# A change to a kernel

A Trainium2 kernel in raw Bass. Each change is traced through the code before it is run; then its result is given, and at the end why.

## The inputs

From the reference program:

~~~python
kernel_name = 'mk_decoder_preln_d1_seqx_r8_6795c0'
~~~

The reference program's inputs, by name, type and shape:

~~~text
x: float32 [128, 64, 128]
ctx_1024: float32 [128, 64, 128]
mask_BxS2_if1: int32 [128, 64]
L0_attn_Wq: float32 [128, 128]
L0_attn_Wk: float32 [128, 128]
L0_attn_Wv: float32 [128, 128]
L0_attn_Wo: float32 [128, 128]
L0_ffn_ln_scale: float32 [128]
L0_ffn_ln_bias: float32 [128]
L0_ffn_gate_w: float32 [8, 128]
L0_ffn_Wg: float32 [8, 128, 256]
L0_ffn_Wu: float32 [8, 128, 256]
L0_ffn_Wd: float32 [8, 256, 128]
L0_ffn_sWg: float32 [128, 256]
L0_ffn_sWu: float32 [128, 256]
L0_ffn_sWd: float32 [256, 128]
~~~

## The kernel

This version passes the check below. Parts that the changes do not touch are left out, as marked.

~~~python
import numpy as np
import concourse.bass as bass
from concourse import mybir
from contextlib import ExitStack
F32 = mybir.dt.float32
BF16 = mybir.dt.bfloat16
F32R = mybir.dt.float32r
I32 = mybir.dt.int32
ALU = mybir.AluOpType
ACT = mybir.ActivationFunctionType
AX = mybir.AxisListType.X
P = 128
SEQS, T, D = 128, 64, 128
TOKENS = SEQS * T
H, DH = 16, 8
HALF = DH // 2
# ... lines 17 to 19 left out
GS = GT * P // T
GN = GT * P
R, C = 8, 2
NP = GS // 2
RH = R // 2
PN = 2 * R * T
TQ = T // 2
QUARTERS = [(s, q) for s in range(2) for q in (0, TQ)]
E9 = DH + 1
SHARED_FROM = GROUPS + 2
BEHIND = 4
RING = 4
E, INTER, TOP = 8, 256, 2
CH = INTER // P
LN_EPS, DEN_EPS, TOP_EPS = 1e-5, 1e-6, 1e-5
SCALE = DH ** -0.5
# ... lines 36 to 40 left out
ROW = D + 2
# ... lines 42 to 46 left out
TILE_BITS = 7
C_STEPS = 21
X_FIRST = 4 * GT
B_LOADS = 4
# ... lines 51 to 57 stand in the diff
def shape_constants():
    c = np.zeros((P, CONST_N), np.float32)
    def part(name):
        return c[:, CONST_AT[name]:CONST_AT[name] + CONST[name]]
    p = np.arange(P)
    part("ident")[:] = np.eye(P)
    part("late")[:] = np.where((p % T)[:, None] < np.arange(T)[None, :], NEVER, 0.0)
    inv = np.float32(10000.0) ** (-np.arange(HALF, dtype=np.float32) / np.float32(HALF))
    ang = (p % T).astype(np.float32)[:, None] * inv[None, :].astype(np.float32)
# ... lines 67 to 73 stand in the diff
    part("region")[:] = np.arange(E)[None, :] * REGION
    n = np.arange(GT * TOP)
    part("place")[:] = p[:, None] + (n // TOP * P + n % TOP * TOKENS)[None, :]
    part("upto")[:] = np.tril(np.ones((E, E))).reshape(1, -1)
    part("tile")[:] = np.arange(TILE_MAX)[None, :]
    return c
def on(g):
    return not isinstance(g, int) or 0 <= g < GROUPS
def since(g, first):
    return not isinstance(g, int) or g >= first
def decoder_block(nc, x, ctx, mask, wq, wk, wv, wo, ln_scale, ln_bias, gate_w, wg, wu, wd, swg, swu, swd,
                  consts, out):
    routed = nc.dram_tensor("routed", [E * REGION + SPARE * P, ROW], F32, kind="Internal").ap()
    mixed = nc.dram_tensor("mixed", [TOP * TOKENS, D], F32, kind="Internal").ap()
    with ExitStack() as stack:
        def sb(name, shape, dt=F32):
            room_of[name] = -(-nc.sbuf_base // SB_ALIGN) * SB_ALIGN
            return stack.enter_context(nc.sbuf_tensor(name, shape, dt))
# ... lines 92 to 94 left out
        pair_x = stack.enter_context(nc.psum_tensor("pair_x", [P, PN], F32))
        pair_y = stack.enter_context(nc.psum_tensor("pair_y", [P, PN], F32))
        banks = [pair[:, n * 512:(n + 1) * 512] for pair in (pair_x, pair_y) for n in range(2)]\
            + [stack.enter_context(nc.psum_tensor(f"bank{n}", [P, 512], F32)) for n in range(4, 8)]
        A_O, B_O, FRONT0, FRONT1 = 4, 5, 6, 7
        S_UP, S_O = ((0, 1), (2, 3)), (4, 5)
        F_UP, F_HT, F_X, F_O = (0, 1, 2), (3, 4), 6, (5, 7)
        X = sb("X", [P, TILES, D])
        xfT = sb("xfT", [P, TOKENS])
        con = sb("con", [P, CONST_N])
        wqkvT = sb("wqkvT", [P, 3 * D])
        woT = sb("woT", [P, D])
# ... lines 107 to 109 left out
        shared_up_w = sb("shared_up_w", [P, 2, INTER])
        shared_down_w = sb("shared_down_w", [P, CH, D])
        shares = sb("shares", [P, P], BF16)
        before = sb("before", [P, P], BF16)
        ones = sb("ones", [P, P], BF16)
        never = sb("never", [P, C, T], BF16)
        query = sb("query", [P, T], BF16)
        minus_half = sb("minus_half", [P, GT])
# ... lines 118 to 125 stand in the diff
        a_nm = sb("a_nm", [P, GT])
        a_xn = sb("a_xn", [P, GT, D])
        a_xnT = sb("a_xnT", [P, GN])
        qk = sb("qk", [P, GT * 2 * D])
# ... lines 130 to 138 stand in the diff
        a_rec = sb("a_rec", [P, 2, R * C])
        a_y = sb("a_y", [P, GT, D])
        a_yT = sb("a_yT", [P, GN])
        b_stat = sb("b_stat", [P, GT, 6])
# ... lines 143 to 145 left out
        b_xn = sb("b_xn", [P, GT, D])
        ctxP = sb("ctxP", [P, GT, D])
        ctxD = sb("ctxD", [P, GS, D])
        maskB = sb("maskB", [P, GN], I32)
        ctxT = sb("ctxT", [P, 2, GN])
        bias = sb("bias", [P, 2, GN], BF16)
        Kblk = sb("Kblk", [P, RING, 2, RH, T])
        Cblk = sb("Cblk", [P, 2, GS, 2, C, RH // 2, 2, E9])
        mx = sb("mx", [P, 2, 2 * R])
        Ex = sb("Ex", [P, 2, 2, 2, RH, T])
        ExT = sb("ExT", [P, 2, 2, R // 2, C, T])
        b_rec = sb("b_rec", [P, 2, R * C])
# ... lines 158 to 182 left out
        t_end = sb("t_end", [1, E])
        t_ge = Kblk[0:1].rearrange("p m s r n -> p (m s r n)")[:, 0:TILE_MAX * E].rearrange("p (n e) -> p n e", e=E)
        t_e = sb("t_e", [1, TILE_MAX])
        t_st = sb("t_st", [1, TILE_MAX])
# ... lines 187 to 196 stand in the diff
        wup_lo = in_room_of("KQ", "wup_lo", [P, E, 2, INTER], F32R)
        f_x = in_room_of("ExT", "f_x", [P, UNROLL, ROW], F32)
        f_xT_hi = in_room_of("phi", "f_xT_hi", [P, 3, P], F32R)
        f_xT_lo = in_room_of("qT", "f_xT_lo", [P, 3, P], F32R)
        s_x_hi = in_room_of("qk", "s_x_hi", [P, 2, GN], F32R)
        s_x_lo = in_room_of("rot", "s_x_lo", [P, 2, GN], F32R)
        shared_up_hi = in_room_of("a_xn", "shared_up_hi", [P, 2, INTER], F32R)
        shared_up_lo = in_room_of("a_xnT", "shared_up_lo", [P, 2, INTER], F32R)
        f_sg, f_h, f_hT = (room[:, n * 3 * INTER:(n + 1) * 3 * INTER].rearrange("p (m i) -> p m i", i=INTER)
                           for room, n in ((qk[:, :], 0), (rot[:, :], 0), (Am[:].rearrange("p m i s r n -> p (m i s r n)"), 0)))
        f_y = in_room_of("Ex", "f_y", [P, UNROLL, D], F32)
        y_in = Cblk[:].rearrange("p m b i c r q e -> p (m b i c r q e)")
# ... lines 209 to 215 stand in the diff
            c_ps c_posd c_hitd c_atd c_read c_idxd c_tick c_sc0 c_sc1
            t_ch t_done t_spare t_padded
            s_xh s_xl s_up s_si s_hd s_dn s_ac
            f_xT_ps f_xTd f_xTl w_hi w_lo f_up f_si f_hd f_hT_ps f_hTd f_dn f_yd
            y_ad y_sum y_st""".split()
        S = {n: stack.enter_context(nc.semaphore(n)) for n in names}
# ... lines 222 to 256 left out
        def _(sp):
# ... lines 258 to 265 left out
            def load_ctx(j):
                sp.dma_start(ctxP[:, :, :], ctx_p[:, group(j), :]).then_inc(S["b_in"], 16)
                for half in range(2):
                    sp.dma_start(ctxD[half * T:(half + 1) * T, :, :],
                                 ctx_v[:, bass.ds(j * GS, GS), :]).then_inc(S["b_in"], 16)
                sp.dma_start(maskB[:, :], mask[bass.ds(j * GS, GS), :].rearrange("b k -> (b k)")
                             .rearrange("(o n) -> o n", o=1).to_broadcast([P, GN])).then_inc(S["b_in"], 16)
# ... lines 273 to 276 left out
            sp.dma_start(shared_down_w[:, :, :], swd.rearrange("(c i) d -> i c d", c=CH)).then_inc(S["s_in"], 16)
# ... lines 278 to 282 left out
            with sp.Fori(1, GROUPS) as j:
# ... lines 284 to 286 left out
                sp.wait_ge(S["b_bi"], j)
                sp.wait_ge(S["b_cTd"], j)
                load_ctx(j)
            sp.wait_ge(S["a_s"], NP * GROUPS)
            sp.wait_ge(S["b_s"], NP * GROUPS)
            for n, w in enumerate((wg, wu)):
                sp.dma_start(wup[:, :, n, :], w.rearrange("e d i -> d e i")).then_inc(S["ffw_in"], 16)
# ... lines 294 to 328 left out
        def _(pe):
# ... lines 330 to 333 left out
            pe.transpose(banks[1][:, 0:E], b_xn[0:E, 0, :], ident[0:E, 0:E]).then_inc(S["set_ps"], 1)
            pe.wait_ge(S["set_z"], 1)
            pe.wait_ge(S["set_d"], SET_DVE)
            pe.matmul(banks[1][:, E:2 * E], rot[:, 0:P], rot[:, P:P + E], start=True, stop=True).then_inc(S["set_ps2"], 1)
            pe.wait_ge(S["set_cp"], 2)
            def a_norm_T(f, d):
# ... lines 340 to 342 left out
                elif since(f, 1):
                    pe.wait_ge(S["a_ph"], 2 * f)
                for t in range(GT):
                    ins = pe.transpose(banks[FRONT0][:, t * P:(t + 1) * P], a_xn[:, t, :], ident)
                ins.then_inc(S["a_xnT_ps"], 1)
            def a_project(f, h):
                if on(h):
                    pe.wait_ge(S["b_cTd"], h + 1)
                elif f >= 1:
                    pe.wait_ge(S["a_ph"], 2 * f)
                pe.wait_ge(S["a_xnTd"], f + 1)
                for m, bank in enumerate((FRONT1, FRONT0)):
                    for t in range(2):
                        n = 2 * m + t
                        ins = pe.matmul(banks[bank][:, t * 2 * D:(t + 1) * 2 * D], a_xnT[:, n * P:(n + 1) * P],
                                        wqkvT[:, 0:2 * D], start=True, stop=True)
                    ins.then_inc(S["a_qk_ps"], 1)
            def a_project_v(f):
# ... lines 361 to 369 stand in the diff
                v = rot[:, :].rearrange("p (t a d) -> p t a d", t=GT, a=2)
                w = phi[:, :].rearrange("p (t a d) -> p t a d", t=GT, a=2)
                for t in range(GT):
                    out_t = banks[bank][:, t * P:(t + 1) * P]
                    pe.matmul(out_t, v[:, t, a, :], ident, start=True, stop=False, is_transpose=True)
                    ins = pe.matmul(out_t, w[:, t, a, :], ident, start=False, stop=True, is_transpose=True)
                return ins
            def a_q_T(f, h, c):
# ... lines 378 to 381 left out
                elif on(h):
                    pe.wait_ge(S["a_x1"], h + 1)
                else:
                    pe.wait_ge(S["a_vd"], C * f + C)
                turned_T(FRONT1, 0).then_inc(S["a_qT_ps"], 1)
            def a_k_T(f, h, d):
                if on(d):
                    pe.wait_ge(S["c_read"], d + 1)
# ... lines 390 to 399 stand in the diff
                    pe.wait_ge(S["a_am"], NP * a + j)
                for i in range(2):
                    half = slice(i * T, (i + 1) * T)
# ... lines 403 to 415 stand in the diff
                    pe.wait_ge(S["a_yd"], 2 * a + 1)
                elif j == 0:
                    if not since(a, 1):
                        pe.wait_ge(S["set_cp"], 3)
                    pe.wait_ge(S["a_vd"], C * a + C)
                    if since(a, 1):
                        pe.wait_ge(S["a_yd"], 2 * a)
                num = banks[A_O][:, j % 2 * H * E9:(j % 2 + 1) * H * E9]\
                    .rearrange("p (i c r e) -> p i c r e", i=2, c=C, e=E9)
                for r in range(R):
# ... lines 426 to 432 stand in the diff
                if on(f):
                    pe.wait_ge(S["a_qkd"], 2 * f + 2)
                elif on(d):
                    pe.wait_ge(S["c_ch"], C_STEPS * d + 1)
                for t in range(GT):
                    ins = pe.transpose(banks[FRONT0][:, t * P:(t + 1) * P], a_y[:, t, :], ident)
                ins.then_inc(S["a_yT_ps"], 1)
            def a_out(h, f):
                if on(f):
                    pe.wait_ge(S["a_vd"], C * f + C)
                else:
                    pe.wait_ge(S["b_cTd"], h + 1)
                pe.wait_ge(S["a_yTd"], h + 1)
                for t in range(GT):
                    ins = pe.matmul(banks[FRONT1][:, t * D:(t + 1) * D], a_yT[:, t * P:(t + 1) * P], woT[:, :],
                                    start=True, stop=True)
                ins.then_inc(S["a_o"], 1)
# ... lines 450 to 456 stand in the diff
                    ins = pe.transpose(banks[FRONT1][:, b * P:(b + 1) * P], ctxP[:, b, :], ident)
                ins.then_inc(S["b_cT_ps"], 1)
            def b_norm_T(h, f):
                pe.wait_ge(S["b_xnd"], GT * h + GT)
                if on(f):
                    pe.wait_ge(S["a_ph"], 2 * f + 1)
# ... lines 463 to 489 stand in the diff
                    pe.wait_ge(S["a_am"], NP * a + a_j + 1)
                else:
                    pe.wait_ge(S["b_eTd"], NP * b + j)
                for s in range(2):
                    for rp in range(R // 2):
                        ins = pe.transpose(banks[s][:, rp * P:(rp + 1) * P],
                                           Ex[:, j % 2, rp // 2, s, rp % 2 * 2:rp % 2 * 2 + 2, :]
                                           .rearrange("p r n -> p (r n)"), ident)
                ins.then_inc(S["b_eT_ps"], 1)
            def b_values(b, j, par):
                pe.wait_ge(S["b_eTd"], NP * b + j + 1)
                if j == NP // 2:
                    pe.wait_ge(S["b_yd"], 2 * b + 1)
                elif j == 0:
                    pe.wait_ge(S["b_cb"], 4 * b + 4)
                    if since(b, 1):
                        pe.wait_ge(S["b_yd"], 2 * b)
                for n in range(R):
                    i, c, r = n // RH, n // 2 % C, n % 2
# ... lines 509 to 515 stand in the diff
            def c_norm_T(c, h, par):
                pe.wait_ge(S["c_xf"], GT * c + GT)
                if on(h):
                    pe.wait_ge(S["a_x1"], h + 1)
                for t in range(GT):
                    ins = pe.transpose(banks[FRONT1][:, t * P:(t + 1) * P], c_row[:, par, t, 0, 0:D], ident)
                ins.then_inc(S["c_xfT_ps"], 1)
            def c_logits(c, f, d):
                if on(f):
                    pe.wait_ge(S["a_ph"], 2 * f + 2)
# ... lines 526 to 528 left out
                for t in range(GT):
                    ins = pe.matmul(banks[FRONT0][:, t * E:(t + 1) * E], c_xfT[:, t * P:(t + 1) * P], gateT[:, :],
                                    start=True, stop=True)
                ins.then_inc(S["c_lg_ps"], 1)
            def c_positions(d, h):
                pe.wait_ge(S["c_seld"], d + 1)
                if on(h):
                    pe.wait_ge(S["a_yTd"], h + 1)
                bank = banks[FRONT0]
                pe.matmul(bank[:, 0:GT * E], before[:, :], c_sel[:, :, :].rearrange("p t e -> p (t e)"),
                          start=True, stop=False, skip_group_check=True)
                for t in range(GT - 1):
                    later = GT - 1 - t
                    pe.matmul(bank[:, (t + 1) * E:GT * E], ones[:, :],
                              c_sel[:, t:t + 1, :].to_broadcast([P, later, E]), start=False, stop=False,
                              skip_group_check=True)
# ... lines 545 to 548 left out
            def s_up(i):
                if i == 0:
                    pe.wait_ge(S["s_in"], 3 * 16)
                    pe.wait_ge(S["w_lo"], 1)
                    pe.wait_ge(S["a_yd"], 2 * GROUPS)
                    pe.wait_ge(S["b_eTd"], NP * GROUPS)
                pe.wait_ge(S["s_xl"], i + 1)
                for c in range(CH):
                    if i:
                        pe.wait_ge(S["s_hd"], CH * i + c - 1)
                    for m in range(2):
                        for n, (w_part, x_part) in enumerate(((shared_up_hi, s_x_hi), (shared_up_hi, s_x_lo),
# ... lines 561 to 564 left out
            def s_down(i):
                pe.wait_ge(S["s_hd"], CH * i + CH)
# ... lines 567 to 570 left out
                for t in range(GT):
                    for c in range(CH):
                        ins = pe.matmul(banks[S_O[i % 2]][:, t * D:(t + 1) * D], s_h[:, i % 2, c, t * P:(t + 1) * P],
                                        shared_down_w[:, c, :], start=(c == 0), stop=(c == CH - 1))
                ins.then_inc(S["s_dn"], 1)
            def step(s, par):
                f, a, h, b, c, d = s + 1, s, s - 1, s - 2, s - 3, s - BEHIND
                odd = 1 - par
# ... lines 579 to 586 stand in the diff
                        b_ctx_T(h, a)
                    if j == 0 and on(f):
                        a_norm_T(f, d)
                    if j == 1 and on(h):
# ... lines 591 to 598 stand in the diff
                        b_probs_T(last_b, last_j, a, j)
                    if j == (0 if s_is_last(s) else 2) and on(d):
                        c_positions(d, h)
                    shared(s, 2 * j)
# ... lines 603 to 625 left out
            pe.wait_ge(S["ffw_in"], (2 + CH) * 16)
            pe.wait_ge(S["w_lo"], 1 + E)
            pe.wait_ge(S["t_done"], 1)
            def tile_T(t, u):
# ... lines 630 to 633 left out
                pe.transpose(banks[F_X][:, 0:P], f_x[:, u, 0:D], ident).then_inc(S["f_xT_ps"], 1)
# ... lines 635 to 652 left out
            def tile_down(t, u, e):
# ... lines 654 to 657 left out
                for c in range(CH):
                    ins = pe.matmul(banks[F_O[n % 2]][:, 0:D], f_hT[:, u % 3, c * P:(c + 1) * P],
                                    wdn[:, bass.ds(e, 1), c, :].rearrange("p o d -> p (o d)"),
                                    start=(c == 0), stop=(c == CH - 1))
# ... lines 662 to 676 left out
        @block.scalar
        def _(act):
            act.wait_ge(S["set_ps"], 1)
            act.copy(wqkvT[:, :], banks[0][:, 0:3 * D]).then_inc(S["set_cp"], 1)
# ... lines 681 to 688 stand in the diff
                    act.activation(dst(t), src(t), ACT.Identity, bias=nm[:, t:t + 1], scale=rs[:, t:t + 1]).then_inc(s_xn, 1)
            def x_tile(i):
                return lambda t: X[:, bass.ds(i * GT + t, 1), :].rearrange("p o d -> p (o d)")
            def a_norm(f):
                if since(f, 1):
                    act.wait_ge(S["a_xnT_ps"], f)
                normalise(f, x_tile(f), a_rs, a_nm, lambda t: a_xn[:, t, :], S["a_rsd"], S["a_xnd"])
            def a_norm_evac(f):
                act.wait_ge(S["a_xnT_ps"], f + 1)
                act.copy(a_xnT[:, :], banks[FRONT0][:, :]).then_inc(S["a_xnTd"], 1)
            def a_qk_evac(f):
                if since(f, 1):
                    act.wait_ge(S["a_ph"], 2 * f)
                for m, bank in enumerate((FRONT1, FRONT0)):
                    act.wait_ge(S["a_qk_ps"], 2 * f + m + 1)
                    act.copy(qk[:, m * GN:(m + 1) * GN], banks[bank][:, :]).then_inc(S["a_qkd"], 1)
            def a_v_evac(f, par):
                if since(f, 2):
                    act.wait_ge(S["a_av"], NP * (f - 1))
                else:
                    act.wait_ge(S["set_z"], SET_ZERO)
# ... lines 710 to 717 stand in the diff
                    act.wait_ge(s_T, f + 1)
                    act.activation(qk[:, m * GN:(m + 1) * GN], banks[bank][:, :], ACT.Relu, scale=-1.0)\
# ... lines 720 to 732 stand in the diff
            def a_mask(a, j):
                act.wait_ge(S["a_s"], NP * a + j + 1)
                if since(a, 1) or j >= 2:
                    act.wait_ge(S["a_av"], NP * a + j - 1)
                act.activation(Am[:, j % 2].rearrange("p i s r n -> p (i s r n)"), pair_x[:, :], ACT.Relu)\
                    .then_inc(S["a_am"], 1)
            def b_context(h, par, i):
                act.wait_ge(S["b_in"], B_LOADS * 16 * (h + 1))
                if since(h, 2):
                    act.wait_ge(S["b_av"], NP * (h - 1))
                src = ctxD[:, :, :].rearrange("p b (i r q e) -> p i q b r e", i=2, q=2, e=DH)
                for q in range(2):
                    act.activation(Cblk[:, par, :, i, :, :, q, 0:DH].rearrange("p b c r e -> p b (c r) e"), src[:, i, q],
                                   ACT.Copy, scale=halves[:, q:q + 1])\
                        .then_inc(S["b_cb"], 1)
            def b_norm(h):
                if since(h, 1):
                    act.wait_ge(S["b_qT_ps"], h)
                normalise(h, x_tile(h), b_rs, b_nm, lambda t: b_xn[:, t, :], S["b_rsd"], S["b_xnd"])
            def b_norm_evac(h, par):
# ... lines 753 to 761 stand in the diff
                act.activation(probs, probs, ACT.Exp, scale=SCALE).then_inc(S["b_e"], 1)
            def b_probs_evac(b, j):
                act.wait_ge(S["b_eT_ps"], NP * b + j + 1)
                if since(b, 1) or j >= 2:
                    act.wait_ge(S["b_av"], NP * b + j - 1)
                act.copy(ExT[:, j % 2].rearrange("p s r c q -> p (s r c q)"), pair_x[:, :]).then_inc(S["b_eTd"], 1)
            def c_norm(c, par):
                if since(c, 2):
                    act.wait_ge(c_sc[par], 16 * TOP * GT // 2 * (c - par))
                normalise(c, x_tile(c), c_rs, c_nm, lambda t: c_row[:, par, t, 0, 0:D], S["c_rsd"], S["c_xf"])
            def c_norm_evac(c, par):
                act.wait_ge(S["c_xfT_ps"], c + 1)
                if since(c, 1):
                    act.wait_ge(S["c_lg_ps"], c)
                act.copy(c_xfT[:, :], banks[FRONT1][:, :]).then_inc(S["c_xfTd"], 1)
            def c_keep(c):
                act.wait_ge(S["c_xfTd"], c + 1)
                act.copy(xfT[:, bass.ds(c * GN, GN)], c_xfT[:, :]).then_inc(S["c_keep"], 1)
            def c_second_row(c, par):
                act.wait_ge(S["c_xf"], GT * c + GT)
                act.copy(c_row[:, par, :, 1, 0:D], c_row[:, par, :, 0, 0:D]).then_inc(S["c_cp"], 1)
            def c_exp(c):
                act.wait_ge(S["c_ch"], C_STEPS * c + 3)
                for t in range(GT):
                    act.activation(c_p[:, t, :], c_p[:, t, :], ACT.Exp, scale=-1.0, bias=c_m[:, t:t + 1]).then_inc(S["c_ex"], 1)
            def s_high(i):
                if i >= 2:
                    act.wait_ge(S["s_up"], CH * (i - 1))
                else:
                    act.wait_ge(S["a_ph"], 2 * GROUPS)
                act.wait_ge(S["c_keep"], i + 1)
                act.copy(s_x_hi[:, i % 2, :], xfT[:, i * GN:(i + 1) * GN]).then_inc(S["s_xh"], 1)
            def s_silu(i):
                for c in range(CH):
                    act.wait_ge(S["s_up"], i * CH + c + 1)
                    if i:
                        act.wait_ge(S["s_hd"], (i - 1) * CH + c + 1)
                    act.activation(s_sg[:, c, :], banks[S_UP[c][0]][:, :], ACT.Silu).then_inc(S["s_si"], 1)
            def step(s, par):
                e, f, a, h, b, c, d = s + 2, s + 1, s, s - 1, s - 2, s - 3, s - BEHIND
                odd = 1 - par
                for k in range(GS):
# ... lines 804 to 808 left out
                    if k == 5 and on(c):
                        c_norm_evac(c, odd)
# ... lines 811 to 815 left out
                        a_qk_evac(f)
                    if k == 2 and on(h):
                        a_out_evac(h)
                    if k == 3 and on(c):
# ... lines 820 to 827 stand in the diff
                        b_exp(b, j)
                    if k == 7 and on(c):
                        c_keep(c)
                        c_second_row(c, odd)
# ... lines 832 to 835 left out
                    if k in (2, 4) and on(h):
                        b_context(h, odd, k // 2 - 1)
                    if k == 2 and on(f):
                        a_v_evac(f, odd)
# ... lines 840 to 845 left out
            def tile_T_evac(t, u):
# ... lines 847 to 850 left out
                act.copy(f_xT_hi[:, u % 3, :], banks[F_X][:, 0:P]).then_inc(S["f_xTd"], 1)
            def tile_silu(t, u):
                act.wait_ge(S["f_up"], t * UNROLL + u + 1)
                act.activation(f_sg[:, u % 3, :], banks[F_UP[u % 3]][:, 0:INTER], ACT.Silu).then_inc(S["f_si"], 1)
            def tile_end(t, u):
                act.wait_ge(S["f_dn"], t * UNROLL + u + 1)
                act.activation(f_y[:, u, :], banks[F_O[(t * UNROLL + u) % 2]][:, 0:D], ACT.Copy, scale=f_x[:, u, D:D + 1]).then_inc(S["f_yd"], 1)
# ... lines 858 to 867 left out
        def _(pool):
            pool.memset(rot[:, 0:P], 1.0).then_inc(S["set_z"], 1)
            pool.memset(pad[:, :], 0.0).then_inc(S["set_z"], 1)
            pool.memset(shares[:, :], 1.0 / T).then_inc(S["set_z"], 1)
# ... lines 872 to 874 left out
            pool.memset(Vblk[:, :, :, :, :, :], 0.0).then_inc(S["set_z"], 1)
# ... lines 876 to 878 left out
            rows = row.rearrange("p (s r o) -> p s r o", s=1, o=1).to_broadcast([P, 2, RH, T])
# ... lines 880 to 896 left out
            def a_block(g, j, par):
                if j == 0:
                    pool.wait_ge(S["a_ph"], 2 * g + 1)
                if since(g, 1):
                    pool.wait_ge(S["a_s"], NP * (g - 1) + j + 1)
                build(Qblk, qT[:, par, :], j).then_inc(S["a_qb"], 1)
            def b_block(g, j, par):
                if j == 0:
                    pool.wait_ge(S["b_cTd"], g + 1)
                if since(g, 1):
                    pool.wait_ge(S["b_s"], NP * (g - 1) + j + 1)
                build(Kblk, ctxT[:, par, :], j).then_inc(S["b_kb"], 1)
            def b_bias(h, par):
                pool.tensor_scalar(bias[:, par, :], maskB[:, :], 0.0, MASKED, ALU.is_equal, ALU.mult)\
                    .then_inc(S["b_bi"], 1)
            def a_rope(f):
                pool.wait_ge(S["a_qkd"], 2 * f + 2)
                if since(f, 1):
                    pool.wait_ge(S["a_kT_ps"], f)
                src = qk[:, :].rearrange("p (n s f) -> p n s f", s=2, f=HALF)
                dst = phi[:, :].rearrange("p (n s f) -> p n s f", s=2, f=HALF)
# ... lines 918 to 934 left out
            def split_shared_weights():
                pool.wait_ge(S["s_in"], 3 * 16)
                pool.wait_ge(S["a_xnT_ps"], GROUPS)
                pool.wait_ge(S["a_vd"], C * GROUPS)
# ... lines 939 to 942 left out
            def split_weights(e):
                pool.wait_ge(S["ffw_in"], (2 + CH) * 16)
                pool.wait_ge(S["s_up"], CH * (WUP_N // GN))
                pool.tensor_copy(wup_hi[:, e, :, :], wup[:, e]).then_inc(S["w_hi"], 1)
                pool.wait_ge(S["w_hi"], e + 2)
                pool.tensor_tensor(wup_lo[:, e, :, :], wup[:, e], wup_hi[:, e, :, :], ALU.subtract).then_inc(S["w_lo"], 1)
            def step(s, par):
                e, f, a, h, b, c, d = s + 2, s + 1, s, s - 1, s - 2, s - 3, s - BEHIND
                odd = 1 - par
                for k in range(GS):
# ... lines 953 to 970 left out
                    if k in (6, 7) and on(f):
                        a_block(f, k - 6, odd)
                    if k < 2 and on(d - 1) and not s_is_last(s - 1):
                        c_scatter(d - 1, odd, k + 2)
# ... lines 975 to 979 left out
                    if isinstance(s, int) and s == GROUPS and k == GS - 1:
                        split_shared_weights()
                    if s_is_last(s):
                        for n in range(max(3 * (k - 2), 0), min(3 * (k - 1), E)):
                            split_weights(n)
            pool.wait_ge(S["set_z"], SET_ZERO - 1)
            rsqrt(0, a_rs, a_nm, S["a_ve"], S["a_pw"], S["a_rsd"])
# ... lines 987 to 994 stand in the diff
                                               mark.rearrange("p (b i) r -> p b i r", i=1).to_broadcast([P, GS, 2, RH // 2]))
            ins.then_inc(S["set_z"], 1)
            steps(step)
            def tile_scatter(t, u):
                pool.wait_ge(S["f_yd"], t * UNROLL + u + 1)
                pool.indirect_dma_start(mixed[:, :],
                                        bass.IndirectOffsetOnAxis(ap=f_x[:, u, D + 1:D + 2].bitcast(I32), axis=0),
# ... lines 1002 to 1009 left out
        def _(dve):
            def statistics(i, src, stat, mv, rs, nm, s_st, s_ag, s_ve, s_xn):
# ... lines 1012 to 1014 left out
                if since(i, 1):
# ... lines 1016 to 1022 left out
            def x_tile(i):
                return lambda t: X[:, bass.ds(i * GT + t, 1), :].rearrange("p o d -> p (o d)")
            def a_statistics(f):
                dve.wait_ge(S["x_in2" if since(f, X_FIRST // GT) else "x_in1" if f else "x_in0"], 16)
# ... lines 1027 to 1034 stand in the diff
                                  cos.rearrange("p (o f) -> p o f", o=1).to_broadcast([P, n, HALF]), ALU.mult)\
                    .then_inc(S["a_r1"], 1)
            def a_feature(f, par):
# ... lines 1038 to 1044 stand in the diff
                dve.wait_ge(S["a_av"], NP * g + (m + 1) * (NP // 2))
                num = banks[A_O][:, 0:2 * H * E9].rearrange("p (t n e) -> p t n e", t=2, e=E9)
                dve.tensor_scalar(a_den[:, :, :], num[:, :, :, DH], DEN_EPS, None, ALU.max).then_inc(S["a_dn"], 1)
                dve.wait_ge(S["a_dn"], 2 * g + m + 1)
                dve.reciprocal(a_rec[:, :, :], a_den[:, :, :]).then_inc(S["a_rc"], 1)
                dve.wait_ge(S["a_rc"], 2 * g + m + 1)
                if m == 0 and since(g, 1):
                    dve.wait_ge(S["a_yT_ps"], g)
                dve.tensor_tensor(a_y[:, 2 * m:2 * m + 2, :].rearrange("p t (n e) -> p t n e", e=DH), num[:, :, :, 0:DH],
                                  a_rec[:, :, :].rearrange("p t (n o) -> p t n o", o=1).to_broadcast([P, 2, H, DH]),
                                  ALU.mult).then_inc(S["a_yd"], 1)
            def a_residual(h):
                dve.wait_ge(S["a_o"], h + 1)
                xs = X[:, group(h), :]
                dve.tensor_tensor(xs, xs, banks[FRONT1][:, :].rearrange("p (t d) -> p t d", t=GT), ALU.add)\
                    .then_inc(S["a_x1"], 1)
                dve.wait_ge(S["a_x1"], h + 1)
            def b_statistics(h):
                statistics(h, x_tile(h), b_stat, b_mv, b_rs, b_nm, S["b_st"], S["b_ag"], S["b_ve"], S["b_xnd"])
            def b_context(h, par):
                dve.wait_ge(S["b_cT_ps"], h + 1)
                dve.wait_ge(S["b_in"], B_LOADS * 16 * (h + 1))
                if since(h, 2):
                    dve.wait_ge(S["b_s"], NP * (h - 1))
                dve.scalar_tensor_tensor(ctxT[:, par, :], maskB[:, :], 0.0, banks[FRONT1][:, :], ALU.not_equal, ALU.mult)\
                    .then_inc(S["b_cTd"], 1)
            def b_shift(b, j):
                dve.wait_ge(S["b_s"], NP * b + j + 1)
                scores = pair_y[:, :].rearrange("p (r n) -> p r n", n=T)
                dve.tensor_reduce(mx[:, j % 2, :], scores, AX, ALU.max).then_inc(S["b_mx"], 1)
                dve.wait_ge(S["b_mx"], NP * b + j + 1)
                if since(b, 1) or j >= 2:
                    dve.wait_ge(S["b_eT_ps"], NP * b + j - 1)
                dve.tensor_tensor(Ex[:, j % 2].rearrange("p i s r n -> p (i s r) n"), scores,
                                  mx[:, j % 2, :].rearrange("p (r o) -> p r o", o=1).to_broadcast([P, 2 * R, T]),
                                  ALU.subtract).then_inc(S["b_sb"], 1)
            def b_divide(g, m):
                dve.wait_ge(S["b_av"], NP * g + (m + 1) * (NP // 2))
                num = banks[B_O][:, 0:2 * H * E9].rearrange("p (t n e) -> p t n e", t=2, e=E9)
                dve.reciprocal(b_rec[:, :, :], num[:, :, :, DH]).then_inc(S["b_rc"], 1)
# ... lines 1085 to 1142 left out
            def c_index(d, par):
                dve.wait_ge(S["c_ps"], d + 1)
                bank = banks[FRONT0]
# ... lines 1146 to 1148 left out
                dve.tensor_tensor(c_base[:, :], c_base[:, :], bank[:, GT * E:(GT + 1) * E], ALU.add).then_inc(S["c_read"], 1)
# ... lines 1150 to 1188 left out
            def s_low(i):
                if i >= 2:
                    dve.wait_ge(S["s_up"], CH * (i - 1))
# ... lines 1192 to 1194 left out
            def s_hidden(i):
                for c in range(CH):
                    dve.wait_ge(S["s_si"], i * CH + c + 1)
# ... lines 1198 to 1204 left out
            def step(s, par):
                e, f, a, h, b, c, d = s + 2, s + 1, s, s - 1, s - 2, s - 3, s - BEHIND
                odd = 1 - par
# ... lines 1208 to 1257 left out
            dve.memset(pad[:, D + 1:D + 2].bitcast(I32), NOWHERE).then_inc(S["set_d"], 1)
            dve.wait_ge(S["con_in"], 16)
            dve.tensor_copy(before[:, :], const("before")).then_inc(S["set_d"], 1)
            dve.tensor_copy(never[:, :, :], late.rearrange("p (o n) -> p o n", o=1).to_broadcast([P, C, T]))\
                .then_inc(S["set_d"], 1)
            dve.tensor_tensor(query[:, :], ident[:, 0:T], ident[:, T:2 * T], ALU.add).then_inc(S["set_d"], 1)
            dve.tensor_copy(c_base[:, :], const("region")).then_inc(S["set_d"], 1)
            dve.tensor_copy(c_place[:, :, :].rearrange("p t n -> p (t n)"), const("place")).then_inc(S["set_d"], 1)
# ... lines 1266 to 1268 left out
            dve.tensor_scalar(rot[:, P:P + E], banks[1][:, 0:E], lnp[:, 1:2], None, ALU.mult).then_inc(S["set_d"], 1)
# ... lines 1270 to 1282 left out
            def hidden_evac(t, u):
                dve.wait_ge(S["f_hT_ps"], t * UNROLL + u + 1)
                dve.tensor_copy(f_hT[:, u % 3, :], banks[F_HT[(t * UNROLL + u) % 2]][:, 0:INTER]).then_inc(S["f_hTd"], 1)
# ... lines 1286 to 1291 left out
            for i in range(GROUPS):
# ... lines 1293 to 1295 left out
                dve.tensor_tensor(xs, xs, y_in[:, u * GN:(u + 1) * GN], ALU.add).then_inc(S["y_ad"], 1)
                dve.wait_ge(S["y_ad"], i + 1)
                dve.tensor_tensor(xs, xs, y_in2[:, u * GN:(u + 1) * GN], ALU.add).then_inc(S["y_sum"], 1)
# ... lines 1299 to 1319 left out
~~~

## The check

Each version is built for the chip and then run in the instruction-level simulator with its race detector on. The run must end, and the outputs must be finite and agree with the reference within bounds. A version can fail by a data race, a semaphore race, a deadlock, NaN or inf, wrong values, a read of memory that it has not written, or a refusal by the build. The simulator fills memory that was never written with NaN and refuses most reads of bytes that still belong to an earlier tile.

## Change 1, to the kernel above

~~~diff
--- before.py
+++ after.py
@@ -51,7 +51,7 @@
 SET_ZERO, SET_DVE = 9, 8
 Y_RING = 4
 SB_ALIGN = 32
-CONST = {"ident": P, "late": T, "cos": HALF, "turn": C * HALF, "row": RH, "quarter": C, "half": C, "order": E, "before": P,
+CONST = {"ident": P, "late": T, "cos": HALF, "turn": C * HALF, "row": RH, "half": C, "order": E, "before": P,
          "region": E, "place": GT * TOP, "upto": E * E, "tile": TILE_MAX}
 CONST_AT = dict(zip(CONST, np.cumsum([0, *CONST.values()])[:-1].tolist()))
 CONST_N = sum(CONST.values())
@@ -67,7 +67,6 @@
     part("cos")[:] = np.cos(ang)
     part("turn")[:] = np.concatenate([-np.sin(ang), np.sin(ang)], axis=1)
     part("row")[:] = (p // DH % RH)[:, None] == np.arange(RH)[None, :]
-    part("quarter")[:] = (p // (DH * RH) % C)[:, None] == np.arange(C)[None, :]
     part("half")[:] = (p // T)[:, None] == np.arange(C)[None, :]
     part("order")[:] = np.arange(E, 0, -1)[None, :]
     part("before")[:] = p[:, None] < p[None, :]
@@ -118,8 +117,8 @@
         epsilon = sb("epsilon", [P, GT])
         def const(name):
             return con[:, CONST_AT[name]:CONST_AT[name] + CONST[name]]
-        ident, late, cos, turn, row, quarters, halves, order = (
-            const(n) for n in ("ident", "late", "cos", "turn", "row", "quarter", "half", "order"))
+        ident, late, cos, turn, row, halves, order = (
+            const(n) for n in ("ident", "late", "cos", "turn", "row", "half", "order"))
         a_stat = sb("a_stat", [P, GT, 6])
         a_mv = sb("a_mv", [P, GT, 2])
         a_rs = sb("a_rs", [P, GT])
@@ -130,9 +129,9 @@
         rot = sb("rot", [P, GT * 2 * D])
         phi = sb("phi", [P, GT * 2 * D])
         qT = sb("qT", [P, 2, GN])
-        KQ = sb("KQ", [P, 2, 2, GS, C, T])
-        Kc, Qc = KQ[:, 0], KQ[:, 1]
-        Vblk = sb("Vblk", [P, 2, GS, R, C, E9])
+        KQ = sb("KQ", [P, E * 2 * INTER])
+        Kt, Qt = (KQ[:, n * 2 * GN:(n + 1) * 2 * GN].rearrange("p (m n) -> p m n", m=2) for n in range(2))
+        Vblk = sb("Vblk", [P, 2, NP, R, 2, C, E9])
         Qblk = sb("Qblk", [P, RING, 2, RH, T])
         Am = sb("Am", [P, 2, 2, 2, RH, T])
         a_den = sb("a_den", [P, 2, R * C])
@@ -187,10 +186,10 @@
         t_pad = sb("t_pad", [1, E], I32)
         t_expert = sb("t_expert", [1, TILE_MAX], I32)
         t_row = sb("t_row", [1, TILE_MAX], I32)
-        wup = KQ[:, :, :, :, :, :].rearrange("p a m b c n -> p (a m b c n)").rearrange("p (e m i) -> p e m i", e=E, m=2)
+        wup = KQ[:, :].rearrange("p (e m i) -> p e m i", e=E, m=2)
         wdn = Qblk[:].rearrange("p m s r n -> p (m s r n)").rearrange("p (e c d) -> p e c d", e=E, c=CH)
         s_sg = phi[:, :].rearrange("p (c n) -> p c n", c=CH)
-        s_h = Vblk[:, :, :, :, :, :].rearrange("p m b r c e -> p (m b r c e)")[:, 0:2 * CH * GN]\
+        s_h = Vblk[:].rearrange("p m b r q c e -> p (m b r q c e)")[:, 0:2 * CH * GN]\
             .rearrange("p (m c n) -> p m c n", m=2, c=CH)
         WUP_N = E * 2 * INTER
         wup_hi = in_room_of("xfT", "wup_hi", [P, E, 2, INTER], F32R)
@@ -209,7 +208,7 @@
         y_in2 = Kblk[:].rearrange("p m s r n -> p (m s r n)")
         names = """w_in x_in0 x_in1 x_in2 con_in s_in ffw_in set_z set_ps set_cp set_ps2 set_d
             a_st a_ag a_ve a_pw a_rsd a_xnd a_xnT_ps a_xnTd a_qk_ps a_qkd a_v_ps a_vd a_r2 a_r1 a_mn a_ex a_ph
-            a_qT_ps a_kT_ps a_kcd a_qb a_s a_am a_av a_dn a_rc a_yd a_yT_ps a_yTd a_o a_x1
+            a_qT_ps a_kT_ps a_qb a_s a_am a_av a_dn a_rc a_yd a_yT_ps a_yTd a_o a_x1
             b_st b_ag b_ve b_pw b_rsd b_xnd b_qT_ps b_qcd b_in b_cT_ps b_cTd b_bi b_kb b_cb b_s b_mx b_sb
             b_e b_eT_ps b_eTd b_av b_rc b_qt b_yd
             c_st c_ag c_ve c_pw c_rsd c_xf c_cp c_v1 c_v2 c_ve2 c_rsd2 c_xfT_ps c_xfTd c_keep c_lg_ps c_ch c_ex c_seld
@@ -361,9 +360,10 @@
                 pe.wait_ge(S["a_qkd"], 2 * f + 1)
                 for b in range(GS):
                     for c in range(C):
-                        ins = pe.matmul(banks[FRONT1][c * T:(c + 1) * T, b * T:(b + 1) * T],
+                        ins = pe.matmul(banks[FRONT1][c * T:(c + 1) * T, :]
+                                        .rearrange("p (b i r q e) -> p b q i r e", b=NP, i=2, q=2, e=DH)[:, b // 2, b % 2],
                                         a_xnT[:, b * T:(b + 1) * T],
-                                        wqkvT[:, 2 * D:3 * D].rearrange("p (i c x) -> p c i x", i=2, c=C)[:, c],
+                                        wqkvT[:, 2 * D:3 * D].rearrange("p (i c x) -> p c i x", i=2, c=C)[:, (b + c) % C],
                                         start=True, stop=True)
                 ins.then_inc(S["a_v_ps"], 1)
             def turned_T(bank, a):
@@ -390,10 +390,10 @@
                 elif on(h):
                     pe.wait_ge(S["a_yTd"], h + 1)
                 turned_T(FRONT0, 1).then_inc(S["a_kT_ps"], 1)
-            def a_scores(a, j, par):
+            def a_mask_first(a, j):
                 pe.wait_ge(S["a_qb"], NP * a + j + 1)
                 if j == 0:
-                    pe.wait_ge(S["a_kcd"], C * a + C)
+                    pe.wait_ge(S["a_ph"], 2 * a + 2)
                 if since(a, 2) and not (isinstance(a, int) and NP * (a - 2) + j < 2):
                     pe.wait_ge(S["b_eTd"], NP * (a - 2) + j - 1)
                 elif not (isinstance(a, int) and a == 0 and j == 0):
@@ -403,13 +403,40 @@
                     pe.matmul(banks[i][:, :].rearrange("p (r n) -> p r n", n=T), never[half].rearrange("p c n -> p (c n)"),
                               query[half, :].rearrange("p (o n) -> p o n", o=1).to_broadcast([T, 2 * RH, T]),
                               start=True, stop=False)
+            def b_mask_first(b, j, par):
+                pe.wait_ge(S["b_kb"], NP * b + j + 1)
+                if j == 0:
+                    pe.wait_ge(S["b_qcd"], b + 1)
+                    pe.wait_ge(S["b_bi"], b + 1)
+                if not (isinstance(b, int) and b == 0 and j == 0):
+                    pe.wait_ge(S["b_sb"], NP * b + j)
+                for i in range(2):
+                    half = slice(i * T, (i + 1) * T)
+                    keys = bias[half, par, 2 * j * T:2 * (j + 1) * T].rearrange("p (s r n) -> p s r n", s=2, r=1)\
+                        .to_broadcast([T, 2, RH, T])
+                    pe.matmul(banks[2 + i][:, :].rearrange("p (s r n) -> p s r n", s=2, r=RH), shares[half, :], keys,
+                              start=True, stop=False)
+            def quarter_scores(first_bank, stationary, moving, j, s, q, par):
+                rows, half = slice(q * DH * RH, (q + 1) * DH * RH), (q + s) % C
+                return pe.matmul(banks[first_bank + q // C][half * T:(half + 1) * T, s * RH * T:(s + 1) * RH * T],
+                                 stationary[rows, par, (2 * j + s) * T:(2 * j + s + 1) * T], moving[rows, j, s, :, :],
+                                 start=False, stop=True, skip_group_check=True)
+            def scores(a, b, j, par):
+                if on(a):
+                    a_mask_first(a, j)
+                if on(b):
+                    b_mask_first(b, j, par)
                 for s in range(2):
-                    for i in range(2):
-                        half = slice(i * T, (i + 1) * T)
-                        ins = pe.matmul(banks[i][:, s * RH * T:(s + 1) * RH * T],
-                                        Kc[half, par, 2 * j + s, :, :].rearrange("p c n -> p (c n)"),
-                                        Qblk[half, j, s, :, :], start=False, stop=(s == 1))
-                ins.then_inc(S["a_s"], 1)
+                    for q in range(2 * C):
+                        if on(a):
+                            ins_a = quarter_scores(0, Kt, Qblk, j, s, q, par)
+                    for q in range(2 * C):
+                        if on(b):
+                            ins_b = quarter_scores(2, Qt, Kblk, j, 1 - s, q, par)
+                if on(a):
+                    ins_a.then_inc(S["a_s"], 1)
+                if on(b):
+                    ins_b.then_inc(S["b_s"], 1)
             def a_values(a, j, par):
                 pe.wait_ge(S["a_am"], NP * a + j + 1)
                 if j == NP // 2:
@@ -426,7 +453,7 @@
                     for s, q in QUARTERS:
                         ins = pe.matmul(num[s * T + q:s * T + q + TQ, r // RH, :, r % RH, :],
                                         Am[:, j % 2, r // RH, s, r % RH, q:q + TQ],
-                                        Vblk[:, par, 2 * j + s, r, :, :], start=True, stop=True)
+                                        Vblk[:, par, j, r, s, :, :], start=True, stop=True)
                 ins.then_inc(S["a_av"], 1)
             def a_out_T(h, f, d):
                 pe.wait_ge(S["a_yd"], 2 * h + 2)
@@ -450,7 +477,7 @@
             def b_ctx_T(h, a):
                 pe.wait_ge(S["b_in"], B_LOADS * 16 * (h + 1))
                 if not isinstance(h, int) or h >= 1:
-                    pe.wait_ge(S["b_qcd"], C * h)
+                    pe.wait_ge(S["b_qcd"], h)
                 else:
                     pe.wait_ge(S["a_ph"], 2 * a + 1)
                 for b in range(GS // 2):
@@ -463,27 +490,6 @@
                 for t in range(GT):
                     ins = pe.transpose(banks[FRONT1][:, t * P:(t + 1) * P], b_xn[:, t, :], ident)
                 ins.then_inc(S["b_qT_ps"], 1)
-            def b_scores(b, j, par):
-                pe.wait_ge(S["b_kb"], NP * b + j + 1)
-                if j == 0:
-                    pe.wait_ge(S["b_qcd"], C * b + C)
-                    pe.wait_ge(S["b_bi"], b + 1)
-                if not (isinstance(b, int) and b == 0 and j == 0):
-                    pe.wait_ge(S["b_sb"], NP * b + j)
-                for i in range(2):
-                    half = slice(i * T, (i + 1) * T)
-                    keys = bias[half, par, 2 * j * T:2 * (j + 1) * T].rearrange("p (s r n) -> p s r n", s=2, r=1)\
-                        .to_broadcast([T, 2, RH, T])
-                    pe.matmul(banks[2 + i][:, :].rearrange("p (s r n) -> p s r n", s=2, r=RH), shares[half, :], keys,
-                              start=True, stop=False)
-                for s in range(2):
-                    k = 2 * j + s
-                    for i in range(2):
-                        half = slice(i * T, (i + 1) * T)
-                        ins = pe.matmul(banks[2 + i][:, s * RH * T:(s + 1) * RH * T],
-                                        Qc[half, par, k, :, :].rearrange("p c n -> p (c n)"), Kblk[half, j, s, :, :],
-                                        start=False, stop=(s == 1))
-                ins.then_inc(S["b_s"], 1)
             def b_probs_T(b, j, a, a_j):
                 pe.wait_ge(S["b_e"], NP * b + j + 1)
                 if on(a):
@@ -509,7 +515,7 @@
                     at = j % 2 * H * E9 + n * 2 * E9
                     for s, q in QUARTERS:
                         ins = pe.matmul(banks[B_O][s * T + q:s * T + q + TQ, at:at + 2 * E9],
-                                        ExT[:, j % 2, s, 2 * i + r, c, q:q + TQ],
+                                        ExT[:, j % 2, s, 2 * i + r, (c + s) % C, q:q + TQ],
                                         Cblk[:, par, 2 * j + s, i, c, r, :, :].rearrange("p q e -> p (q e)"),
                                         start=True, stop=True)
                 ins.then_inc(S["b_av"], 1)
@@ -579,8 +585,7 @@
                 for j in range(NP):
                     last_b, last_j = pair_before(b, j)
                     older_b, older_j = pair_before(last_b, last_j)
-                    if on(a):
-                        a_scores(a, j, par)
+                    scores(a, b, j, par)
                     if on(older_b):
                         b_values(older_b, older_j, par if j > 1 else odd)
                     if j == 0 and on(h):
@@ -591,8 +596,6 @@
                         a_out_T(h, f, d)
                     if j == 2 and on(c):
                         c_norm_T(c, h, odd)
-                    if on(b):
-                        b_scores(b, j, par)
                     if j == 1 and on(f):
                         a_project_v(f)
                     if on(last_b):
@@ -681,8 +684,6 @@
             act.copy(woT[:, :], banks[0][:, 3 * D:4 * D]).then_inc(S["set_cp"], 1)
             act.wait_ge(S["set_ps2"], 1)
             act.mul(gate_sum[:, :], banks[1][:, E:2 * E], -1.0).then_inc(S["set_cp"], 1)
-            def by_sequence(bank):
-                return banks[bank][:, :].rearrange("p (b n) -> p b n", n=T)
             def normalise(i, src, rs, nm, dst, s_rs, s_xn):
                 act.wait_ge(s_rs, i + 1)
                 for t in range(GT):
@@ -710,8 +711,9 @@
                 act.wait_ge(S["a_v_ps"], f + 1)
                 for c in range(C):
                     rows = slice(c * T, (c + 1) * T)
-                    act.copy(Vblk[rows, par, :, :, c, 0:DH],
-                             banks[FRONT1][rows, :].rearrange("p (b r e) -> p b r e", r=R, e=DH))\
+                    places = Vblk[rows, par].rearrange("p b r q c e -> p (b r) (q c) e")
+                    act.copy(places[:, :, c:4 - c:3 - 2 * c, 0:DH],
+                             banks[FRONT1][rows, :].rearrange("p (n q e) -> p n q e", q=2, e=DH))\
                         .then_inc(S["a_vd"], 1)
             def a_exp(f):
                 for m, (bank, s_T) in enumerate(((FRONT1, S["a_qT_ps"]), (FRONT0, S["a_kT_ps"]))):
@@ -720,13 +722,6 @@
                         .then_inc(S["a_mn"], 1)
                 act.wait_ge(S["a_mn"], 2 * f + 2)
                 act.activation(qk[:, :], qk[:, :], ACT.Exp, scale=-1.0).then_inc(S["a_ex"], 1)
-            def a_k_spread(f, par):
-                act.wait_ge(S["a_ph"], 2 * f + 2)
-                if since(f, 2):
-                    act.wait_ge(S["a_s"], NP * (f - 1))
-                for c in range(C):
-                    act.activation(Kc[:, par, :, c, :], rot[:, 0:GN].rearrange("p (b n) -> p b n", n=T), ACT.Copy,
-                                   scale=quarters[:, c:c + 1]).then_inc(S["a_kcd"], 1)
             def a_out_evac(h):
                 act.wait_ge(S["a_yT_ps"], h + 1)
                 act.copy(a_yT[:, :], banks[FRONT0][:, :]).then_inc(S["a_yTd"], 1)
@@ -753,9 +748,7 @@
                 act.wait_ge(S["b_qT_ps"], h + 1)
                 if since(h, 2):
                     act.wait_ge(S["b_s"], NP * (h - 1))
-                for c in range(C):
-                    act.activation(Qc[:, par, :, c, :], by_sequence(FRONT1), ACT.Copy, scale=quarters[:, c:c + 1])\
-                        .then_inc(S["b_qcd"], 1)
+                act.copy(Qt[:, par, :], banks[FRONT1][:, :]).then_inc(S["b_qcd"], 1)
             def b_exp(b, j):
                 act.wait_ge(S["b_sb"], NP * b + j + 1)
                 probs = Ex[:, j % 2].rearrange("p i s r n -> p (i s r n)")
@@ -820,8 +813,6 @@
                         c_norm(c, odd)
                     if k == 5 and on(f):
                         a_exp(f)
-                    if k == 7 and on(f):
-                        a_k_spread(f, odd)
                     if k == 7 and on(h):
                         b_norm_evac(h, odd)
                     if k % 2 and on(b):
@@ -987,8 +978,10 @@
             pool.wait_ge(S["con_in"], 16)
             for m in range(2):
                 for c in range(C):
-                    mark = halves[:, c:c + 1].rearrange("p (a o) -> p a o", o=1)
-                    pool.tensor_copy(Vblk[:, m, :, :, c, DH], mark.to_broadcast([P, GS, R]))
+                    for q in range(2):
+                        half = (c + q) % C
+                        mark = halves[:, half:half + 1].rearrange("p (a o) -> p a o", o=1)
+                        pool.tensor_copy(Vblk[:, m, :, :, q, c, DH], mark.to_broadcast([P, NP, R]))
                     for q in range(2):
                         mark = halves[:, q:q + 1].rearrange("p (a o) -> p a o", o=1)
                         ins = pool.tensor_copy(Cblk[:, m, :, :, c, :, q, DH],
@@ -1027,8 +1020,6 @@
                 statistics(f, x_tile(f), a_stat, a_mv, a_rs, a_nm, S["a_st"], S["a_ag"], S["a_ve"], S["a_xnd"])
             def a_rotate(f):
                 dve.wait_ge(S["a_qkd"], 2 * f + 2)
-                if since(f, 1):
-                    dve.wait_ge(S["a_kcd"], C * f)
                 n = GT * 2 * H * 2
                 dve.tensor_tensor(rot[:, :].rearrange("p (n f) -> p n f", f=HALF),
                                   qk[:, :].rearrange("p (n f) -> p n f", f=HALF),
@@ -1038,7 +1029,8 @@
                 dve.wait_ge(S["a_ex"], f + 1)
                 if since(f, 2):
                     dve.wait_ge(S["a_qb"], NP * (f - 1))
-                for m, (bank, dst) in enumerate(((FRONT1, qT[:, par, :]), (FRONT0, rot[:, 0:GN]))):
+                    dve.wait_ge(S["a_s"], NP * (f - 1))
+                for m, (bank, dst) in enumerate(((FRONT1, qT[:, par, :]), (FRONT0, Kt[:, par, :]))):
                     dve.scalar_tensor_tensor(dst, banks[bank][:, :], 0.0, qk[:, m * GN:(m + 1) * GN], ALU.max, ALU.add)\
                         .then_inc(S["a_ph"], 1)
             def a_divide(g, m):
~~~

### Trace

**Step 1. The diff in order.**
- Constants: "quarter" leaves CONST and its fill; CONST_N shrinks by 2; `quarters` goes.
- KQ becomes flat [P, 4096]; views Kt and Qt are [P, 2, 512]. Vblk becomes [P, 2, NP, R, 2, C, E9].
- `wup` and `s_h` are re-viewed; semaphore `a_kcd` goes.
- `a_project_v`: strided PSUM output, and the weight half is chosen by `(b + c) % C`.
- `a_scores` and `b_scores` become two mask functions plus `quarter_scores`, merged in `scores`, called first in each j.
- `a_values` and `b_values`: new indices. `b_ctx_T`: b_qcd counts one per group.
- ScalarE: `a_v_evac` strided; `a_k_spread` and `by_sequence` removed; `b_norm_evac` is one copy into Qt.
- GpSimd: Vblk marks per (c, q).
- VectorE: `a_rotate` loses a wait; `a_feature` writes Kt and waits on a_s.

**Step 2. Sizes and views.** GN = 512, GS = 8, NP = 4, T = 64. KQ was 2·2·8·2·64 = 4096 floats and is now 8·2·256 = 4096. Kt takes columns 0..1023, Qt 1024..2047. `wup` views all 4096, as wup_lo's room needs. Vblk was 2·8·8·2·9 = 2304 and is 2·4·8·2·2·9 = 2304; `s_h` takes 2048 of it. The unchanged `pool.memset(Vblk[:, :, :, :, :, :], 0.0)` gives six indices to seven dimensions; partial indexing such as `Am[:, j % 2]` is already in use, so the last dimension stays whole. Nothing grows.

**Step 3. Where does each score land?** `rows` is 32q..32q+31, bank `first_bank + q // C`, half `(q + s) % C`, columns s·256..s·256+255. For a, s = 0: q0 goes to bank 0 half 0, q1 to bank 0 half 1, q2 and q3 likewise in bank 1. For s = 1: q0 to bank 0 half 1, q1 to bank 0 half 0. Each (bank, half, s) region is written exactly once. Stationary is [32, 64], moving [32, 4, 64], so output [64, 256], matching. Start partitions 0/32/64/96 for rows and 0/64 for output are among those that the Trainium skill's TensorE page lists as tile positions.

**Step 4. Does the accumulation hold?** The mask matmul writes all 512 columns and 128 partitions of its bank with `start=True`, so the bits of the whole bank are set. The quarters have `start=False` and add; by the Trainium skill's PSUM page `stop` has no effect on hardware. No second start touches the bank until the next pair. The quarters skip the group check, which `c_positions` also does; how an unskipped opening meets skipped closings there is not shown.

**Step 5. Do two row tiles meet in one bank × quadrant?** The PSUM page says that writes from different row tiles into one bank × quadrant can collide. Within one s, the two quarters of a bank use different halves, hence different quadrants. Across s, with a and b both on: a s0 q1 uses tile (row 1, half 1) into bank 0; a s1 q0 uses tile (row 0, half 1) into bank 0 half 1. Between them `1 - s` makes b's q0 use that same array tile (row 0, half 1). With only a on (steps 0 and 1), nothing occupies that tile, and only q2 and q3 lie between. The same pattern occurs for b alone at the end. Overlap there is possible on silicon; the TensorE page says matmuls start and complete in program order, but does not exclude overlap. This stays an open risk, not a demonstrated fault of the simulated run. The masks use rows 0..63 for bank 0 and 64..127 for bank 1, overlapping the rows of their own quarters.

**Step 6. The a-side values.** Partition half h at sequence s holds quarter c = (h + s) % 2. In `a_project_v`, rows of half c at b = 2j + s receive `[:, (b + c) % C]`, the same choice. The output view (b i r q e) is 4·2·4·2·8 = 512, and the selected piece is [2, 4, 8] = 64 elements for a moving [2, 32]. The evacuation's slice `c:4 - c:3 - 2 * c` gives 0, 3 for c = 0 and 1, 2 for c = 1, that is (s0, c0), (s1, c1), then (s0, c1), (s1, c0). Both sides are [64, 32, 2, 8]. The marks use half `(c + q) % C`, agreeing. `Vblk[:, par, j, r, s, :, :]` is [P, 2, 9], what `num` expects. Other blocks keep zero from the memset. Values agree.

**Step 7. The b-side values.** Qt gives queries on the half's partitions; Ex keeps (i, s, r, n). After the transpose, ExT's fourth index is the half. Head part c lies in half `(c + s) % C`, which is what `b_values` reads. The bias through `shares` is the same on every output partition, so the swap does not disturb it, and the causal mask `never` is repeated for both c.

**Step 8. Kt's writer and readers.** `a_feature(f, ...)` increments a_ph to 2f+2 after writing Kt; `a_mask_first` waits `2 * a + 2` at j = 0. Overwrite: for f = 2, a_s ≥ 4, all of group 0's scores; f = 3 needs 8. `ins_a` is the last a matmul and matmuls complete in order, so the count covers all sixteen halves of a group's pairs. The load into `wup` still waits NP·GROUPS on both a_s and b_s.

**Step 9. Does removing a_kcd expose rot?** `a_rotate(f)` overwrites rot, which TensorE reads in `turned_T`. VectorE's earlier `a_feature(f - 1)` waited a_ex ≥ f, and `a_exp(f - 1)` waited a_qT_ps and a_kT_ps ≥ f. Nothing else reads the k half of rot now, since the copy that did is gone. Those waits still order the overwrite.

**Step 10. b_qcd.** One increment per group: `b_mask_first` waits b + 1, `b_ctx_T` waits h, for FRONT1 evacuated by group h-1. `b_norm_evac` still waits b_s ≥ NP·(h-1) before reusing Qt. h = 2 needs 4, group 0's four pairs. Counts agree.

**Step 11. Does hoisting b's waits close a cycle?** `scores(j)` waits b_sb ≥ 4b + j, which is `b_shift(b, j - 1)`. That needs b_s of pair j-1, already issued, and b_eT_ps ≥ 4b + j - 2; `b_probs_T` of pair j-2 went out in iteration j-1. The a wait b_eTd ≥ 4(a-2) + j - 1 likewise concerns pair j-2. `a_block` needs a_s of the previous group. VectorE's and GpSimd's step order is left out, so whether their queues place something from iteration j ahead of `b_shift(j - 1)` cannot be read; the printed waits contain no cycle.

**Step 12. Weighing.** Layout, values, counts and buffer reuse agree in every printed line. The riskiest new access is the Kt overwrite in `a_feature`, closed by `dve.wait_ge(S["a_s"], NP * (f - 1))`. Remaining doubts rank as: a row-tile PSUM conflict when only one of a and b runs, then an order cycle in unseen lines, then the group check. None is shown certain; the forecast is a pass.

Verdict before the run: it passes the check (chance of passing: 66 in 100).

### Result

The version failed with a data race.

~~~text
PsumBankConflict: PSUM bank conflict (core 0): PE WRITE(pair_x) and the earlier PE WRITE(pair_x) both use PSUM bank 0, partitions 64-95, and nothing orders them: the earlier instruction is PE instruction #50 and engine PE is only synchronized with PE instructions through #46. PSUM collision: two Tensor Engine matmuls from different row tiles (stationary operands at SBUF partitions 32 and 0, tiling mode 32x64) write the same PSUM bank quadrant (partitions 64-127 and 64-127) without ordering. The PE array runs different row tiles of one tiling mode concurrently; on trn2 this is NRT error 1004 (PSUM_COLLISION) at 4 or more fp32 columns per matmul and silently wrong sums at 1-2 columns.
Prior Instruction I-2373 :  PE Matmult out=[dt.float32@pair_x_set+65536:[[1024, 64], [1, 256]]] in=[dt.float32@Qblk_set+65536:[[2048, 32], [1, 256]], dt.float32@KQ_set+131072:[[4096, 32], [1, 64]]] start_tensor_calc=False stop_tensor_calc=True tile_size=(32, 64) tile_position=(32, 64) 
Current Instruction I-2376 :  PE Matmult out=[dt.float32@pair_x_set+65792:[[1024, 64], [1, 256]]] in=[dt.float32@Qblk_set+256:[[2048, 32], [1, 256]], dt.float32@KQ_set+64:[[4096, 32], [1, 64]]] start_tensor_calc=False stop_tensor_calc=True tile_size=(32, 64) tile_position=(0, 64) 
~~~

## Why change 1 failed

Another version passed the same check. Against the failing version (the hunks that bear on the fault; 7 others are left out):

~~~diff
--- before.py
+++ after.py
@@ -416,11 +415,11 @@
                         .to_broadcast([T, 2, RH, T])
                     pe.matmul(banks[2 + i][:, :].rearrange("p (s r n) -> p s r n", s=2, r=RH), shares[half, :], keys,
                               start=True, stop=False)
-            def quarter_scores(first_bank, stationary, moving, j, s, q, par):
-                rows, half = slice(q * DH * RH, (q + 1) * DH * RH), (q + s) % C
+            def quarter_scores(first_bank, stationary, moving, j, s, q, half, par):
+                rows = slice(q * DH * RH, (q + 1) * DH * RH)
                 return pe.matmul(banks[first_bank + q // C][half * T:(half + 1) * T, s * RH * T:(s + 1) * RH * T],
                                  stationary[rows, par, (2 * j + s) * T:(2 * j + s + 1) * T], moving[rows, j, s, :, :],
-                                 start=False, stop=True, skip_group_check=True)
+                                 start=False, stop=(s == 1))
             def scores(a, b, j, par):
                 if on(a):
                     a_mask_first(a, j)
@@ -429,10 +428,10 @@
                 for s in range(2):
                     for q in range(2 * C):
                         if on(a):
-                            ins_a = quarter_scores(0, Kt, Qblk, j, s, q, par)
+                            ins_a = quarter_scores(0, Kt, Qblk, j, s, q, q % C, par)
                     for q in range(2 * C):
                         if on(b):
-                            ins_b = quarter_scores(2, Qt, Kblk, j, 1 - s, q, par)
+                            ins_b = quarter_scores(2, Qt, Kblk, j, s, q, 1 - q % C, par)
                 if on(a):
                     ins_a.then_inc(S["a_s"], 1)
                 if on(b):
~~~

The `half = (q + s) % C` of `quarter_scores` gives one PSUM quadrant to two row tiles. For `Kt`, s = 0, q = 1 reads rows 32..63 and writes bank 0, partitions 64..127, columns 0..255: I-2373, tile (32, 64). Then s = 1, q = 0 reads rows 0..31 and writes the same bank and partitions, columns 256..511: I-2376, tile (0, 64). Only s = 0, q = 2 and q = 3 come between, as `on(b)` is false in the first steps. No wait separates the two, and the message reports PE synchronized only through #46 while the earlier write is #50.

The deciding rule stands in the message and in the Trainium skill's PSUM page: different row tiles of one tiling mode may not write one bank × quadrant unsynchronised, whatever the columns.

The repair passes `q % C` for a and `1 - q % C` for b, independent of s. Among the quarter matmuls, each half of each bank then has one row tile, which is a cure. The shown hunks also take b's sequences in the order `s` instead of `1 - s`, drop `skip_group_check=True` and set `stop=(s == 1)`.

A chip would be harmed: that page records error 1004 at four or more fp32 columns, and these matmuls write 256. In the first kernel `a_scores` fed bank i only from rows `half` of the same i, so one row tile per bank.

The trace in hindsight. Step 5 asked the right question and found the right pair, bank and half. It went wrong at its end: "This stays an open risk, not a demonstrated fault of the simulated run." The assumption was that an overlap would have to be shown. The page it cites leaves synchronisation to software and records the measured collision, and the trace had already noted that only q2 and q3 lie between. No wait in `scores` or `quarter_scores` stands between the two writes, so the pair was unordered at the first pair of group 0.

The statement in step 5 that matmuls start and complete in program order is true, for packed tiles too, but it does not keep two row tiles from overlapping; the PSUM page's rule for row tiles governs. Step 12 therefore ranked a fault met at the first pair as a doubt, called the `Kt` overwrite the riskiest new access instead, and forecast a pass. Apart from the fault, step 4's "No second start touches the bank until the next pair" overlooks `b_probs_T`, whose transposes write banks 0 and 1 later in the same iteration; they wait on `a_am` first when a is on, so the scores have been read by then.

Whether the interleaved b quarters order the pair when both are on is not run. Steps 3 and 6 to 10 agree with the printed code.

To carry over. When a change splits a matmul into row tiles, list for each PSUM bank × quadrant which row tiles write it; two different ones of one tiling mode with no synchronisation between them are a fault, even at disjoint columns and on one engine.
